# A change to a kernel

A Trainium2 kernel in Tile for eight cores. Each change is traced through the code before it is run; then its result is given, and at the end why.

## The inputs

From the reference program:

~~~python
kernel_name = 'mk_macaron_d1_jaxref_r8_ae60fc'
_drawn_inputs = setup_float32
def setup_float32(seed: int=0):
    np.random.seed(seed)
    _w = jnp.asarray
    def _L0_attn_setup():
        import jax, jax.numpy as jnp
        import numpy as np
        DIM = 128
        DIM_HEAD = 16
        HEADS = 8
        EPS = 1e-05
        def rms_norm(x, gamma):
            n = jnp.sqrt(jnp.sum(x * x, axis=-1, keepdims=True))
            return gamma * (x / jnp.maximum(n, 1e-12)) * x.shape[-1] ** 0.5
        def second_taylor_expansion(x):
            d = x.shape[-1]
            x0 = jnp.ones(x.shape[:-1] + (1,), dtype=x.dtype)
            x2 = jnp.einsum('...i,...j->...ij', x, x) * 0.5 ** 0.5
            x2 = x2.reshape(x.shape[:-1] + (d * d,))
            return jnp.concatenate([x0, x, x2], axis=-1)
        key = jax.random.key(0)
        ks = jax.random.split(key, 4)
        b, n = (4, 1024)
        dim_inner = DIM_HEAD * HEADS
        x = jax.random.normal(ks[0], (b, n, DIM), dtype=jnp.float32)
        gamma = jnp.ones((DIM,), dtype=jnp.float32)
        w_q = jax.random.normal(ks[1], (DIM, dim_inner), dtype=jnp.float32) * DIM ** (-0.5)
        w_kv = jax.random.normal(ks[2], (DIM, dim_inner * 2), dtype=jnp.float32) * DIM ** (-0.5)
        w_out = jax.random.normal(ks[3], (dim_inner, DIM), dtype=jnp.float32) * dim_inner ** (-0.5)
        return {'x': x, 'gamma': gamma, 'w_q': w_q, 'w_kv': w_kv, 'w_out': w_out}
    _L0_attn_in = _L0_attn_setup()
    def _L0_ffn_setup():
        import jax, jax.numpy as jnp
        import numpy as np
        D, H, O, E, TOPK = (128, 512, 128, 8, 2)
        B, L = (2, 256)
        ROUTE_SCALE = 1.0
        key = jax.random.key(0)
        ks = jax.random.split(key, 7)
        gb = float(np.sqrt(6.0 / (E + D)))
        return {'x': jax.random.normal(ks[0], (B, L, D), dtype=jnp.float32), 'gate_w': jax.random.uniform(ks[1], (E, D), jnp.float32, -gb, gb), 'gate_b': jnp.zeros((E,), jnp.float32), 'w1': jax.random.normal(ks[2], (E, D, H), jnp.float32) * 0.02, 'b1': jnp.zeros((E, H), jnp.float32), 'w2': jax.random.normal(ks[3], (E, H, O), jnp.float32) * 0.02, 'b2': jnp.zeros((E, O), jnp.float32)}
    _L0_ffn_in = _L0_ffn_setup()
    _d = {'L0_attn_x': _L0_attn_in['x'], 'L0_attn_gamma': _L0_attn_in['gamma'], 'L0_attn_w_q': _L0_attn_in['w_q'], 'L0_attn_w_kv': _L0_attn_in['w_kv'], 'L0_attn_w_out': _L0_attn_in['w_out'], 'L0_ffn_gate_w': _L0_ffn_in['gate_w'], 'L0_ffn_gate_b': _L0_ffn_in['gate_b'], 'L0_ffn_w1': _L0_ffn_in['w1'], 'L0_ffn_b1': _L0_ffn_in['b1'], 'L0_ffn_w2': _L0_ffn_in['w2'], 'L0_ffn_b2': _L0_ffn_in['b2']}
    _x0 = _d['L0_attn_x']
    _d['L0_attn_x'] = jax.random.normal(jax.random.fold_in(jax.random.key(0), 1), (8, 512, 128), dtype=_x0.dtype)
    del _x0
    return _d
def setup_float32(seed=0):
    import zlib
    import numpy as np
    out = dict(_drawn_inputs(seed))
    spreads = {'L0_attn_gamma': (1.0, 0.2),
     'L0_ffn_gate_b': (0.0, 0.8),
     'L0_ffn_b1': (0.0, 0.49),
     'L0_ffn_b2': (0.0, 0.1)}
    factors = {}
    for name, (base, spread) in spreads.items():
        noise = np.random.default_rng([zlib.crc32(name.encode()), seed]).standard_normal(out[name].shape)
        drawn = base * np.exp(spread * noise) if base else spread * noise
        out[name] = jnp.asarray(drawn.astype(out[name].dtype))
    for name, factor in factors.items():
        out[name] = (out[name] * factor).astype(out[name].dtype)
    return out
def setup_inputs():
    return {k: jnp.asarray(v).astype(jnp.bfloat16) for k, v in setup_float32(0).items()}
~~~

## The kernel

This version passes the check below. Parts that the changes do not touch are left out, as marked.

~~~python
import ml_dtypes
import numpy as np
import concourse.bass as bass
import concourse.tile as tile
from concourse import mybir
from concourse.ap import AP
BF = mybir.dt.bfloat16
F32 = mybir.dt.float32
ALU = mybir.AluOpType
ACTF = mybir.ActivationFunctionType
AX = mybir.AxisListType
ET = mybir.EngineType
E, D, H, O = 8, 128, 512, 128
NH, DH, NR = 8, 16, 9
C = 4
VW = DH + 1
NT, TR = 2, 64
TH = NH // NT
SW = TH * VW
NF = NR + 2
FOLD = (3, 4, 6, 7)
PARTS = ((6, 7, 8, NR, NR + 1), (0, 1, 2, 3, 4, 5))
def input_shard_spec():
    return {"L0_attn_x": (("core_a", "core_b", "hbm"), None, None)}
def _consts():
    ident = np.eye(128, dtype=np.float32)
# ... lines 27 to 31 left out
        mask[h * DH:(h + 1) * DH, :, h % TH, :] = 1.0 / 32.0
    mask[:, NR - 1] *= 0.5
    mask[:, NR] *= 8.0
    mask[:, NR + 1] = 1.0 / TR
    a = np.concatenate([ident, drop, mask.reshape(128, -1)], axis=1)
    return a.astype(ml_dtypes.bfloat16)
class Bank:
    def __init__(self, cls):
        self.cls, self.left, self.bank, self.writers, self.placed = cls, 0, None, [], None
        self.end = 0
        self.width = NT if cls == "o" else 1
    def f32(self, lo, hi, parts=128):
        return self.bank[0:parts, lo:hi]
    def bf(self, lo, hi, parts=128):
        return self.bank[0:parts, lo // 2:(hi + 1) // 2].bitcast(BF)
class Op:
    __slots__ = ("alts", "fn", "preds", "succs", "prio", "banks", "npred", "ends", "seq")
class Plan:
    CAPS = {"h": 4, "y": 3, "m": 3, "s": 2, "o": 2}
    def __init__(self):
        self.ops, self.writers = [], {}
        self.seq = 0
    def op(self, alts, fn, r=(), w=(), pw=(), pr=(), prio=None, bump=0):
        o = Op()
        o.alts, o.fn, o.succs = alts, fn, []
        o.banks = list(dict.fromkeys([*pw, *pr]))
        preds = []
        for k in r:
            preds += self.writers.get(k, [])
        for b in pr:
            preds += b.writers
        o.preds = list(dict.fromkeys(preds))
        for k in w:
            self.writers.setdefault(k, []).append(o)
        for b in pw:
            b.writers.append(o)
        for b in o.banks:
            b.left += 1
        self.seq += 1
        o.seq = self.seq
        o.prio = (self.seq if prio is None else prio) - bump
        o.npred = len(o.preds)
        for p in o.preds:
            p.succs.append(o)
        self.ops.append(o)
        return o
    @staticmethod
    def lat(a, b):
        if a == b:
            return {"PE": 0, "DVE": 125, "ACT": 140, "POOL": 105}.get(a, 60)
        if a == "DMA":
            return 0
        if a == "PE":
            return 205
        return 175 if b == "PE" else 145
    @staticmethod
    def rate(t):
        return 0.834 if t < 13650 else 0.4155 if t < 17070 else 0.5157
    def cost(self, eng, c, t):
        if eng != "PE":
            return c
        return c[1] * self.rate(t)
    @staticmethod
    def spots(bank_at, width):
        return [(max(bank_at[j] for j in range(i, i + width)), -i) for i in range(0, 8, width) if all(j in bank_at for j in range(i, i + width))]
    def run(self, t0, banks, psum):
        free = {"PE": t0, "DVE": t0, "ACT": t0, "POOL": 12500, "SP": t0}
        used = {k: 0 for k in self.CAPS}
        bank_at = {i: t0 for i in range(len(banks))}
        self.held = {i: [] for i in range(8)}
        ready, order = [], []
        for o in self.ops:
            if o.npred == 0:
                ready.append(o)
        while ready:
            cands = []
            for o in ready:
                new = [b for b in o.banks if b.bank is None]
                if new:
                    if used[new[0].cls] >= self.CAPS[new[0].cls]:
                        continue
                    spots = self.spots(bank_at, new[0].width)
                    if not spots:
                        continue
                    bt = min(spots)[0]
                for eng, (c, pen) in o.alts.items():
                    s = free.get(eng, t0)
                    for p in o.preds:
                        s = max(s, p.ends[1] + self.lat(p.ends[0], eng))
                    if new:
                        s = max(s, bt)
                    cands.append((s, pen, self.cost(eng, c, s), o, eng, c, new))
            best = None
            for s, pen, cc, o, eng, c, new in cands:
                k = s + pen
                for s2, pen2, _, o2, eng2, _, _ in cands:
                    if eng2 == eng and s < s2 + pen2 < s + 0.7 * cc and o2.prio < o.prio - 100 and len(o2.alts) == 1:
                        k = max(k, s2 + 1)
                if best is None or k < best[0][0] - 40 or (k <= best[0][0] + 40 and o.prio < best[0][1]):
                    best = ((k, o.prio), o, eng, c, s, new)
            if best is None:
                raise RuntimeError("plan deadlock")
            _, o, eng, c, s, new = best
            for b in new:
                _, i = min(self.spots(bank_at, b.width))
                i = -i
                for j in range(i, i + b.width):
                    del bank_at[j]
                b.since = s
                b.bank, b.placed = banks[i] if b.width == 1 else psum[:, i:i + b.width, :], i
                used[b.cls] += 1
            e = s + self.cost(eng, c, s)
            if eng != "DMA":
                free[eng] = e
            o.ends = (eng, e)
            order.append((s, len(order), o, eng))
            for b in o.banks:
                b.left -= 1
                b.end = max(b.end, e)
                if b.left == 0:
                    for j in range(b.placed, b.placed + b.width):
                        bank_at[j] = b.end + 190
                        self.held[j].append((b.since, b.end + 190))
                    used[b.cls] -= 1
            ready.remove(o)
            for q in o.succs:
                q.npred -= 1
                if q.npred == 0:
                    ready.append(q)
        order.sort(key=lambda v: (v[0], v[1]))
        return order
    def fillers(self, order, t0, until, make):
        pe = [(s, o.ends[1]) for s, _, o, eng in order if eng == "PE"]
        extra, t = [], t0
        for s, e in pe:
            if t >= until:
                break
            dur = 3 + 512 * self.rate(t)
            n = int((s - t - 60) / dur)
            if n > 0:
                idle = [i for i in range(8) if all(b <= t or a >= s for a, b in self.held[i])]
                if idle:
                    for j in range(n):
                        extra.append((t + j * dur, -1, make(idle[-1]), "PE"))
            t = max(t, e)
        return sorted(order + extra, key=lambda v: (v[0], v[1]))
def kernel(tc, ins, outs):
    nc = tc.nc
# ... lines 180 to 189 left out
    P = Plan()
    V = {"DVE": nc.vector, "POOL": nc.gpsimd, "ACT": nc.scalar}
    with tc.sbuf_pool(name="w", bufs=1) as wp, tc.psum_pool(name="ps", bufs=1) as pp:
        psum = pp.tile([128, 8, 512], F32, name="psum")
        banks = [psum[:, i, :] for i in range(8)]
        def sb(name, shape, dt=BF):
            return wp.tile(shape, dt, name=name)
# ... lines 197 to 220 left out
        vext = sb("vext", [128, C, NH, VW])
# ... lines 222 to 230 left out
        qT = sb("qT", [128, C, 128])
        kext = sb("kext", [128, C, NH, 2 * DH])
        klin = sb("klin", [128, C, NH, DH])
        phik = sb("phik", [128, C, NR, 128])
        phiq = sb("phiq", [128, C, NR, 128])
        sm_ = sb("smask", [128, NF, SW])
        s0 = sb("s0", [1, 1])
        on = sb("on", [128, C, NH, DH])
        oT = sb("oT", [128, C, 128])
        every = [sb("every01", [128, 8, 2, D])] + [sb(f"every{c}", [64, 8, 2 * D]) for c in (2, 3)]
        gbf = [sb(f"gbf{j}", [128, 2, 128]) for j in range(4)]
        nc.vector.memset(gw_sb[:], 0.0)
        nc.vector.memset(b2_sb[:], 0.0)
        for t in gbf:
            nc.gpsimd.memset(t[:], 0.0)
        nc.scalar.preload_act_table_set("natural_log_exp_and_others")
        w1v = w1[:, :, :].rearrange("e d h -> d e h")
        w2v = w2[:, :, :].rearrange("e (p k) o -> p e k o", k=4)
        def dma(q, dst, src, key, at):
            q.dma_start(out=dst, in_=src)
            P.op({"DMA": (0, 0)}, None, w=[key]).prio = at
            arrive[key] = at
        arrive = {}
        def loads(q, *items):
            for dst, src, key, at in items:
                dma(q, dst, src, key, at)
        parts = (slice(0, 1), slice(1, 3), slice(3, 5), slice(5, 8))
        w1l = [(w1r[:, sl, :], w1v[:, sl, :], f"w1r{i}", (12250, 13400, 15400, 18150)[i]) for i, sl in enumerate(parts)]
        w2l = [(w2_sb[:, sl], w2v[:, sl], f"w2{i}", (13800, 14600, 16950, 20050)[i]) for i, sl in enumerate(parts)]
        w1bl = {i: (w1b[0:127, 2 * i - 4:2 * i - 2, :], w1[e0:e0 + 2, D - 1, :].rearrange("(a e) h -> a e h", a=1).to_broadcast([127, 2, H]), f"w1b{i}", at) for i, e0, at in ((2, 3, 16150), (3, 6, 18900))}
        dma(nc.gpsimd, gw_sb[0:E, :], gw[:, :], "gw", 13400)
        loads(nc.sync, (x0[:, 0:2, :], x_in[:, 0:256, :].rearrange("b (p c) d -> p (b c) d", c=2), "x0a", 11020),
              (x0[:, 2:4, :], x_in[:, 256:512, :].rearrange("b (c p) d -> p (b c) d", c=2), "x0b", 11200),
              (w1_sb[127:128, :, :], b1[:, :].rearrange("(a e) h -> a e h", a=1), "b1", 11400), w2l[0], w1l[2], w1bl[2], w2l[2], w1l[3], w1bl[3], w2l[3])
        for c in range(C):
            P.writers[f"x0.{c}"] = P.writers["x0a" if c < 2 else "x0b"]
        dma(nc.gpsimd, gwT[127:128, 0, :], gb[:].rearrange("(a e) -> a e", a=1), "gb", 14300)
        loads(nc.scalar, (ca[:], ca_d[:, 0:256], "ca", 11350), w1l[0], w1l[1], w2l[1])
# ... lines 269 to 275 left out
        def grp_of(e):
            return 0 if e < 1 else 1 if e < 3 else 2 if e < 5 else 3
# ... lines 278 to 283 left out
        nc.gpsimd.memset(vext[:, :, :, DH:VW], 1.0)
        def pe(n, cols, fn, **k):
            P.op({"PE": ((n, cols), 0)}, lambda eng: fn(), **k)
        def dve(cost, fn, **k):
            P.op({"DVE": (cost, 0)}, lambda eng: fn(), **k)
        def act(cost, fn, **k):
            P.op({"ACT": (cost, 0)}, lambda eng: fn(), **k)
        def pool(cost, fn, **k):
            P.op({"POOL": (cost, 0)}, lambda eng: fn(), **k)
        def copy(eng, dst, src):
            if eng == "ACT":
                nc.scalar.copy(dst, src)
            else:
                V[eng].tensor_copy(dst, src)
        def stats(name, x, c):
            st, mv = sb(f"st{name}{c}", [128, 6], F32), sb(f"mv{name}{c}", [128, 2], F32)
            dve(202, lambda: nc.vector.bn_stats(st[:], x[:, c, :]), r=[f"{name}.{c}"], w=[f"st{name}{c}"])
            dve(75, lambda: nc.vector.bn_aggr(mv[:], st[:]), r=[f"st{name}{c}"], w=[f"mv{name}{c}"])
            return mv
        def transpose_to(src, srck, dst, dstk, c):
            b = Bank("m")
            pe(1, 128, lambda: nc.tensor.transpose(b.bf(0, 128), src, ident), r=[srck, "ca"], pw=[b])
            P.op({"DVE": (131, 0), "ACT": (158, 60)}, lambda eng: copy(eng, dst, b.bf(0, 128)), pr=[b], w=[dstk])
        def ln_ffn(i, xname, x, c):
            mv = stats(xname, x, c)
            rs = sb(f"rs{i}{c}", [128, 1], F32)
            act(188, lambda: nc.scalar.activation(rs[:], mv[:, 1:2], ACTF.Ln, bias=eps_t[:]), r=[f"mv{xname}{c}"], w=[f"rsl{i}{c}"])
            act(94, lambda: nc.scalar.activation(rs[:], rs[:], ACTF.Exp, scale=-0.5), r=[f"rsl{i}{c}"], w=[f"rs{i}{c}"])
            xn = xn_f[i]
            dve(256 if i else 223, lambda: nc.vector.tensor_scalar(xn[:, c, 0:D - 1], x[:, c, 0:D - 1], mv[:, 0:1], rs[:], ALU.subtract, ALU.mult), r=[f"rs{i}{c}", f"mv{xname}{c}"], w=[f"xn{i}{c}"])
            transpose_to(xn[:, c, :], f"xn{i}{c}", xT[i][:, c * 128:(c + 1) * 128], f"xT{i}{c}", c)
        def route(i, xname, x, cs):
            n, c0, c1 = len(cs), cs[0], cs[-1] + 1
            u = f"{i}{c0}"
            pl = Bank("m")
            def mm():
                for j, c in enumerate(cs):
                    o = pl.f32(j * E, (j + 1) * E)
                    xt = xT[i][:, c * 128:(c + 1) * 128]
                    nc.tensor.matmul(o, lhsT=xt, rhs=gwT[:, 0, :], start=True, stop=False)
                    nc.tensor.matmul(o, lhsT=xt, rhs=gwT[:, 1, :], start=False, stop=True)
            pe(2 * n, 60 * n, mm, r=[f"xT{i}{c}" for c in cs] + ["gwT", "gb"], pw=[pl])
            lg, t8, ex, em = (sb(f"{nm}{u}", [128, n, E], F32) for nm in ("lg", "t8", "ex", "em"))
            sm, gb_ = sb(f"sm{u}", [128, n, 1], F32), gbf[(c0 // 2 if i == 0 else c0)]
            dve(75, lambda: nc.vector.tensor_copy(lg[:], pl.f32(0, n * E).rearrange("p (n e) -> p n e", n=n)), pr=[pl], w=["lg" + u])
            def mx():
                for j in range(n):
                    nc.vector.max(t8[:, j, :], lg[:, j, :])
            dve(75 * n, mx, r=["lg" + u], w=["t8" + u])
            dve(75, lambda: nc.vector.tensor_tensor(ex[:], lg[:], t8[:, :, 0:1].to_broadcast([128, n, E]), ALU.subtract), r=["t8" + u], w=["exa" + u])
            act(105, lambda: nc.scalar.activation(ex[:], ex[:], ACTF.Exp), r=["exa" + u], w=["ex" + u])
            dve(75, lambda: nc.vector.tensor_tensor(em[:], lg[:], t8[:, :, 1:2].to_broadcast([128, n, E]), ALU.is_ge), r=["t8" + u], w=["ema" + u])
            dve(75, lambda: nc.vector.reduce_sum(sm[:, :, 0], ex[:], AX.X), r=["ex" + u], w=["sma" + u])
            dve(75, lambda: nc.vector.scalar_tensor_tensor(em[:], em[:], 0.5, ex[:], ALU.mult, ALU.mult), r=["ema" + u, "ex" + u], w=["em" + u])
            dve(75, lambda: nc.vector.reciprocal(sm[:], sm[:]), r=["sma" + u], w=["sm" + u])
            dve(75, lambda: nc.vector.tensor_tensor(gb_[:, 0:n, 0:E], em[:], sm[:].to_broadcast([128, n, E]), ALU.mult), r=["em" + u, "sm" + u], w=["gbf" + u])
            dve(75, lambda: nc.vector.tensor_tensor(g[i][:, c0:c1, :], em[:], sm[:].to_broadcast([128, n, E]), ALU.mult), r=["em" + u, "sm" + u], w=["g" + u])
            gT = sb(f"gT{u}", [128, n, 128])
            ptg, pb = Bank("m"), Bank("m")
            def tg():
                for j in range(n):
                    nc.tensor.transpose(ptg.bf(j * 128, (j + 1) * 128), gb_[:, j, :], ident)
            pe(n, 128 * n, tg, r=["gbf" + u, "ca"], pw=[ptg])
            dve(75 + 66 * n, lambda: nc.vector.tensor_copy(gT[:], ptg.bf(0, n * 128).rearrange("p (n t) -> p n t", n=n)), pr=[ptg], w=["gT" + u])
            def bb():
                for j in range(n):
                    nc.tensor.matmul(pb.f32(j * 128, (j + 1) * 128), lhsT=gT[:, j, :], rhs=b2_sb[:], start=True, stop=True)
            pe(n, 128 * n, bb, r=["gT" + u, "b2"], pw=[pb])
            dve(80 + 133 * n, lambda: nc.vector.tensor_tensor(acc[i][:, c0:c1, :], pb.f32(0, n * 128).rearrange("p (n o) -> p n o", n=n), x[:, c0:c1, :], ALU.add), pr=[pb], r=[f"{xname}.{c}" for c in cs], w=[f"acc{i}{c}" for c in cs])
            for c in cs:
                P.writers[f"g{i}{c}"] = P.writers["g" + u]
        def unit(i, c, e, ybank, j):
# ... lines 356 to 358 left out
            def l1():
                for k in range(4):
                    nc.tensor.matmul(hb.f32(k * 128, (k + 1) * 128), lhsT=w1e[:, k, :], rhs=xt, start=True, stop=True)
            pe(4, 512, l1, r=[f"xT{i}{c}", f"w1f{e}", "b1"], pw=[hb])
            h = hT[c][e]
            def relu(eng):
                src = hb.f32(0, 512).rearrange("p (k t) -> p k t", k=4)
                if eng == "ACT":
                    nc.scalar.activation(h[:], src, ACTF.Relu)
                else:
                    nc.vector.tensor_scalar(h[:], src, 0.0, None, ALU.max)
            P.op({"ACT": (478, 0), "DVE": (602, 150)}, relu, pr=[hb], w=[f"h{i}{c}{e}"])
            def l2():
                for k in range(4):
                    nc.tensor.matmul(ybank.f32(j * 128, (j + 1) * 128), lhsT=h[:, k, :], rhs=w2_sb[:, e, k, :], start=(k == 0), stop=(k == 3))
            pe(4, 512, l2, r=[f"h{i}{c}{e}", f"w2{grp_of(e)}"], pw=[ybank])
        def gate_pool(i, c, e0, yb, dst, dstk):
            t, a = yg[i][c][e0 // 4], acc[i]
            k = f"{i}{c}"
            u = f"{k}{e0}"
            gg = g[i][:, c, e0:e0 + 4].rearrange("p (e a) -> p e a", a=1).to_broadcast([128, 4, O])
            dve(602, lambda: nc.vector.tensor_tensor(t[:], yb.f32(0, 512).rearrange("p (e o) -> p e o", e=4), gg, ALU.mult), pr=[yb], r=["g" + k], w=["yga" + u])
            pool(623, lambda: nc.gpsimd.tensor_tensor(t[:, 0:2], t[:, 0:2], t[:, 2:4], ALU.add), r=["yga" + u], w=["ygb" + u])
            pool(383, lambda: nc.gpsimd.tensor_tensor(a[:, c, :], a[:, c, :], t[:, 0, :], ALU.add), r=["ygb" + u, "acc" + k], w=["acc" + k])
            pool(383, lambda: nc.gpsimd.tensor_tensor(dst, a[:, c, :], t[:, 1, :], ALU.add), r=["ygb" + u, "acc" + k], w=[dstk])
        def gate_chain(i, c, e, yb, j, dst, dstk):
            a = acc[i]
            k = f"{i}{c}"
            dve(263, lambda: nc.vector.scalar_tensor_tensor(dst, yb.f32(j * 128, (j + 1) * 128), g[i][:, c, e:e + 1], a[:, c, :], ALU.mult, ALU.add), pr=[yb], r=["g" + k, "acc" + k], w=[dstk])
        def ffn(i, cs, xout, name, split):
            e0 = 0
            for n in split:
                ys = {c: Bank("y") for c in cs}
                for j in range(n):
                    for c in cs:
                        unit(i, c, e0 + j, ys[c], j)
                for c in cs:
                    if n == 4 and c != C - 1:
                        fin_ = e0 == 4
                        gate_pool(i, c, e0, ys[c], xout[:, c, :] if fin_ else acc[i][:, c, :], f"{name}.{c}" if fin_ else f"acc{i}{c}")
                    else:
                        for j in range(n):
                            e = e0 + j
                            last = e == E - 1
                            gate_chain(i, c, e, ys[c], j, xout[:, c, :] if last else acc[i][:, c, :], f"{name}.{c}" if last else f"acc{i}{c}")
                e0 += n
        def attn_pre(c, seq_k, seq_q, last):
            P.seq = seq_k
            k = str(c)
            mv = stats("x1", x1, c)
            vv = sb(f"vv{c}", [128, 1], F32)
            xt = xTA[:, c * 128:(c + 1) * 128]
            if last:
                xc, xtc = sb("xc", [128, D]), sb("xtc", [128, 128])
                dve(196, lambda: nc.vector.tensor_scalar(xc[:], x1[:, c, :], mv[:, 0:1], None, ALU.subtract), r=["mvx1" + k], w=["xc" + k])
            dve(75, lambda: nc.vector.tensor_scalar(vv[:], mv[:, 1:2], 1e-29 / 128.0, None, ALU.max), r=["mvx1" + k], w=["vvb" + k])
            act(95, lambda: nc.scalar.activation(vv[:], vv[:], ACTF.Ln, scale=float(2.0 ** 50)), r=["vvb" + k], w=["vvc" + k])
            act(188, lambda: nc.scalar.activation(vv[:], vv[:], ACTF.Exp, scale=-0.5, bias=e50_t[:]), r=["vvc" + k], w=["vv" + k])
            if last:
                transpose_to(xc[:], "xc" + k, xtc[:], "xtc" + k, c)
            else:
                xtc = xTA[:, c * 128:(c + 1) * 128]
                dve(256, lambda: nc.vector.tensor_scalar(xnA[:, c, :], x1[:, c, :], mv[:, 0:1], vv[:], ALU.subtract, ALU.mult), r=["vv" + k], w=["xnA" + k])
                transpose_to(xnA[:, c, :], "xnA" + k, xt, "xTA" + k, c)
            b = Bank("m")
            def kv():
                nc.tensor.matmul(b.f32(0, 256), lhsT=xtc[:], rhs=wkv_g[:, 0:256], start=True, stop=True)
                nc.tensor.matmul(b.f32(384, 512), lhsT=xtc[:], rhs=wkv_g[:, 256:384], start=True, stop=True)
            pe(2, 384, kv, r=["xtc" + k if last else "xTA" + k, "wkv_g", "wkv_h"], pw=[b])
# ... lines 428 to 433 left out
            if last:
                act(357, lambda: nc.scalar.mul(kout, kin(), vv[:]), pr=[b], r=sc, w=["kext" + k])
                dve(202, lambda: nc.vector.tensor_scalar(vext[:, c, :, 0:DH], vin(), vv[:], None, ALU.mult), pr=[b], r=sc, w=["vext" + k])
            else:
                act(270, lambda: nc.scalar.copy(kout, kin()), pr=[b], w=["kext" + k])
                dve(202, lambda: nc.vector.tensor_copy(vext[:, c, :, 0:DH], vin()), pr=[b], w=["vext" + k])
            kc = kext[:, c]
            part = list(kc.ap[0])
            for name, r0, r1 in (("B", 6, NR), ("A", 1, 6)):
                n = r1 - r0
                in0 = AP(kc.tensor, kc.offset, [part, [0, n], [2 * DH, NH], [1, DH]])
                in1 = AP(kc.tensor, kc.offset + r0, [part, [1, n], [2 * DH, NH], [1, DH]])
                dst = phik[:, c, r0:r1].rearrange("p r (h i) -> p r h i", h=NH)
                cost = 70 + 66 * n
                P.op({"DVE": (cost, 0)} if c >= 2 else {"POOL": (90 + 250 * n, 0), "DVE": (cost, 700)}, lambda eng, dst=dst, in0=in0, in1=in1: V[eng].tensor_tensor(dst, in0, in1, ALU.mult), r=["kext" + k], w=[f"phik{name}{k}"])
            if last:
                dve(263, lambda: nc.vector.scalar_tensor_tensor(phk0, k2(), vv[:], kext[:, c, :, 0:DH], ALU.mult, ALU.mult), r=["kext" + k], pr=[b], w=["phikA" + k])
            else:
                dve(208, lambda: nc.vector.tensor_tensor(phk0, k2(), kext[:, c, :, 0:DH], ALU.mult), r=["kext" + k], pr=[b], w=["phikA" + k])
            pool(230, lambda: nc.gpsimd.tensor_copy(klin[:, c], kext[:, c, :, 0:DH]), r=["kext" + k], w=["klin" + k])
            P.seq = seq_q
            if last:
                dve(163, lambda: nc.vector.tensor_scalar(xnA[:, c, :], xc[:], vv[:], None, ALU.mult), r=["vv" + k, "xc" + k], w=["xnA" + k])
                transpose_to(xnA[:, c, :], "xnA" + k, xt, "xTA" + k, c)
            qb = Bank("m")
            pe(1, 128, lambda: nc.tensor.matmul(qb.f32(0, 128), lhsT=wqs[:, 0].rearrange("p h i -> p (h i)"), rhs=xt, start=True, stop=True), r=["xTA" + k, "wqs"], pw=[qb])
            act(158, lambda: nc.scalar.copy(qT[:, c, :], qb.f32(0, 128)), pr=[qb], w=["qT" + k])
            act(158, lambda: nc.scalar.activation(phiq[:, c, 0, :], qb.f32(0, 128), ACTF.Square), pr=[qb], w=["phiq" + k])
            for half in range(2):
                hb = Bank("m")
                def qs(half=half, hb=hb):
                    for r in range(4):
                        nc.tensor.matmul(hb.f32(r * 128, (r + 1) * 128), lhsT=wqs[:, 1 + half * 4 + r].rearrange("p h i -> p (h i)"), rhs=xt, start=True, stop=True)
                pe(4, 512, qs, r=["xTA" + k, "wqs"], pw=[hb])
                act(478, lambda half=half, hb=hb: nc.scalar.activation(phiq[:, c, 1 + half * 4:5 + half * 4, :], hb.f32(0, 512).rearrange("p (r t) -> p r t", r=4), ACTF.Square), pr=[hb], w=["phiq" + k])
        pgt, pg = Bank("m"), Bank("m")
        for c in (0, 1):
            ln_ffn(0, "x0", x0, c)
        pe(1, 128, lambda: nc.tensor.transpose(pgt.bf(0, 128), gw_sb[:], ident), r=["gw", "ca"], pw=[pgt])
        dve(70, lambda: nc.vector.tensor_copy(gw_t[:], pgt.bf(0, E)), pr=[pgt], w=["gw_t"])
        pe(1, 60, lambda: nc.tensor.matmul(pg.f32(0, E), lhsT=drop, rhs=gw_t[:], start=True, stop=True), r=["gw_t", "ca"], pw=[pg])
        dve(70, lambda: nc.vector.tensor_copy(gwT[0:127, 0, :], pg.f32(0, E, 127)), pr=[pg], w=["gwTa"])
        dve(70, lambda: nc.vector.tensor_tensor(gwT[0:127, 1, :], pg.f32(0, E, 127), gwT[0:127, 0, :], ALU.subtract), pr=[pg], r=["gwTa"], w=["gwT"])
        def fold(e):
            if e in FOLD:
                P.op({"DVE": (340, 0), "POOL": (1110, 0)}, lambda eng: V[eng].tensor_tensor(w1_sb[0:127, e, :], w1r[0:127, e, :], w1b[0:127, FOLD.index(e), :], ALU.subtract), r=[f"w1r{grp_of(e)}", f"w1b{grp_of(e)}"], w=[f"w1f{e}"])
                return
            b = Bank("h")
            pe(1, 512, lambda: nc.tensor.matmul(b.f32(0, 512), lhsT=drop, rhs=w1r[:, e, :], start=True, stop=True), r=[f"w1r{grp_of(e)}", "ca"], pw=[b])
            P.op({"ACT": (478, 0), "DVE": (602, 0)}, lambda eng: copy(eng, w1_sb[0:127, e, :], b.f32(0, 512, 127)), pr=[b], w=[f"w1f{e}"])
        fold(0)
        fold(1)
        P.seq += 100
        base = P.seq
        route(0, "x0", x0, (0, 1))
        for e in range(2, E):
            fold(e)
        P.seq = base - 90
        ffn(0, (0, 1), x1, "x1", (4, 4))
        P.seq = base + 300
        for c in (2, 3):
            ln_ffn(0, "x0", x0, c)
        route(0, "x0", x0, (2, 3))
        pool(894, lambda: nc.gpsimd.tensor_scalar(wkv_g[:, 0:256], wkvr[:], gam[:, 0:1], None, ALU.mult), r=["wkvr", "gam"], w=["wkv_g"])
        wk3 = wkv_g[:, 0:128].rearrange("p (h i) -> p h i", h=NH)
        dve(200, lambda: nc.vector.reduce_sum(ksum[:, :, 0], wk3, AX.X), r=["wkv_g"], w=["ksum"])
        dve(230, lambda: nc.vector.scalar_tensor_tensor(wkv_g[:, 256:384].rearrange("p (h i) -> p h i", h=NH), wk3, 2.0, ksum[:].to_broadcast([128, NH, DH]), ALU.mult, ALU.subtract), r=["ksum"], w=["wkv_h"])
        wqa = wqr[:, :, :]
        wpart = list(wqa.ap[0])
        win0 = AP(wqa.tensor, wqa.offset, [wpart, [0, NR - 1], [2 * DH, NH], [1, DH]])
        win1 = AP(wqa.tensor, wqa.offset + 1, [wpart, [1, NR - 1], [2 * DH, NH], [1, DH]])
        pool(500, lambda: nc.gpsimd.tensor_scalar(wqr[:, :, DH:2 * DH], wqr[:, :, 0:DH], gam[:, 0:1], None, ALU.mult), r=["wqr", "gam"], w=["wqg"])
        pool(500, lambda: nc.gpsimd.tensor_copy(wqr[:, :, 0:DH], wqr[:, :, DH:2 * DH]), r=["wqg"], w=["wqr2"])
        pool(300, lambda: nc.gpsimd.tensor_copy(wqs[:, 0], wqr[:, :, 0:DH]), r=["wqr2"], w=["wqs"])
        pool(2300, lambda: nc.gpsimd.tensor_tensor(wqs[:, 1:NR], win0, win1, ALU.add), r=["wqr2"], w=["wqs"])
        P.seq = base + 400
        ffn(0, (2,), x1, "x1", (4, 4))
        P.seq = base + 450
        ffn(0, (3,), x1, "x1", (2, 2, 2, 1, 1))
        attn_pre(0, base + 520, base + 900, False)
        attn_pre(1, base + 540, base + 920, False)
        attn_pre(2, base + 560, base + 940, False)
        attn_pre(3, base - 100, base + 700, True)
        P.seq = base + 800
        vx = [vext[:, c].rearrange("p h e -> p (h e)") for c in range(C)]
        sbk = [Bank("s"), Bank("s")]
        def state(c):
            def st(fs, bk):
                for j, r in enumerate(fs):
                    if r < NR:
                        lhs = phik[:, c, r, :]
                    elif r == NR:
                        lhs = klin[:, c].rearrange("p h i -> p (h i)")
                    else:
                        lhs = ones[:, 0:128]
                    for q in range(NT):
                        rows = slice(TR * q, TR * q + TR)
                        nc.tensor.matmul(bk.bank[rows, j * SW:(j + 1) * SW], lhsT=lhs[:, rows], rhs=vx[c][:, q * SW:(q + 1) * SW],
                                         start=(c == 0 and j == 0), stop=(c == C - 1), tile_position=(0, TR * q), skip_group_check=True)
            for i, (fs, bk) in enumerate(zip(PARTS, sbk)):
                need = [f"phikB{c}", f"klin{c}"] if i == 0 else [f"phikA{c}"]
                pe(len(fs), len(fs) * SW, lambda fs=fs, bk=bk: st(fs, bk), r=[*need, f"vext{c}", f"st{i}"], w=[f"st{i}"] if c == 0 else [], pw=[bk])
        for c in range(C):
            state(c)
        for i, (fs, bk) in enumerate(zip(PARTS, sbk)):
            n, f0 = len(fs), fs[0]
            dst = sm_[:, f0:f0 + n, :]
            dve(75 + 71 * n, lambda n=n, f0=f0, bk=bk, dst=dst: nc.vector.tensor_tensor(dst, bk.f32(0, n * SW).rearrange("p (r s) -> p r s", r=n), mask[:, f0:f0 + n, :], ALU.mult), pr=[bk], r=["mask"], w=[f"sm{i}"])
        def attn_out(cs):
            po = Bank("o")
            u = str(cs[0])
            for j, c in enumerate(cs):
                for i, fs in enumerate(PARTS):
                    def mm(j=j, c=c, i=i, fs=fs):
                        for r in fs:
                            lhs = phiq[:, c, r, :] if r < NR else qT[:, c, :] if r == NR else ones[:, 0:128]
                            for q in range(NT):
                                rows = slice(TR * q, TR * q + TR)
                                nc.tensor.matmul(po.bank[:, q, j * SW:(j + 1) * SW], lhsT=lhs[rows], rhs=sm_[rows, r, :],
                                                 start=(r == PARTS[0][0]), stop=(r == PARTS[1][-1]), tile_position=(TR * q, 0), skip_group_check=True)
                    pe(len(fs), len(fs) * SW, mm, r=[f"phiq{c}", f"qT{c}", f"sm{i}", "oc" + u], w=["oc" + u], pw=[po])
            n = len(cs)
            dn = sb(f"dn{u}", [128, NT, n, TH, 1], F32)
            pv = lambda: po.bank[:, :, 0:n * SW].rearrange("p q (h e) -> p q h e", e=VW)
            dv = dn[:].rearrange("p q c h a -> p q (c h) a")
            dve(90, lambda: nc.vector.tensor_scalar(dv, pv()[:, :, :, DH:VW], 1e-5, None, ALU.max), pr=[po], w=["dna" + u])
            dve(110, lambda: nc.vector.reciprocal(dn[:], dn[:]), r=["dna" + u], w=["dn" + u])
            for j, c in enumerate(cs):
                dve(200, lambda j=j, c=c: nc.vector.tensor_tensor(on[:, c].rearrange("p (q h) e -> p q h e", q=NT), pv()[:, :, TH * j:TH * (j + 1), 0:DH], dn[:, :, j].to_broadcast([128, NT, TH, DH]), ALU.mult), pr=[po], r=["dn" + u], w=[f"on{c}"])
            for c in cs:
                attn_proj(c)
        def attn_proj(c):
            k = str(c)
            transpose_to(on[:, c].rearrange("p h i -> p (h i)"), "on" + k, oT[:, c, :], "oT" + k, c)
            pf = Bank("m")
            pe(1, 128, lambda: nc.tensor.matmul(pf.f32(0, 128), lhsT=oT[:, c, :], rhs=wo_sb[:], start=True, stop=True), r=["oT" + k, "wo"], pw=[pf])
            dve(210, lambda: nc.vector.tensor_tensor(x2[:, c, :], pf.f32(0, 128), x1[:, c, :], ALU.add), pr=[pf], w=[f"x2.{c}"])
        hold = {}
        def send(c):
            k = f"fin.{c}"
            dst = every[0][:, :, c] if c < 2 else every[c - 1][:]
            how = "R p f -> S p R f" if c < 2 else "R (p a) f -> S p R (a f)"
            def go(eng):
                cc = hold["cc"]
                cc.remote_dma_broadcast_einops(dst, fin[:, c, :], remote_sem=cc.sems[c], repeat=how, sizes=None if c < 2 else {"a": 2})
            P.op({"POOL": (520, 0)}, go, r=[k], w=[f"sent{c}"])
            def store(eng):
                cc = hold["cc"]
                cc.wait_inc(cc.sems[c], 16, acquire=[dst])
                if c == 0:
                    return
                if c == 1:
                    nc.sync.dma_start(out=out[:, 0:256, :].rearrange("b (p c) d -> p b (c d)", c=2), in_=every[0][:].rearrange("p b c d -> p b (c d)"))
                else:
                    nc.sync.dma_start(out=out[:, c * 128:(c + 1) * 128, :].rearrange("b (p a) d -> p b (a d)", a=2), in_=dst)
            P.op({"SP": (2000, 0)}, store, r=[f"sent{c}"])
        for cs in ((0,), (1,), (2, 3)):
            P.seq = 2000 + 60 * cs[0]
            attn_out(cs)
            for c in cs:
                P.seq = 2020 + 60 * c
                ln_ffn(1, "x2", x2, c)
                route(1, "x2", x2, (c,))
        for c in range(C):
            P.seq = 2030 + 100 * c
            ffn(1, (c,), fin, "fin", ((4, 4), (4, 4), (2, 2, 2, 2), (2, 2, 1, 1, 1, 1))[c])
            send(c)
        for o in P.ops:
            if o.fn is None:
                o.ends = ("DMA", o.prio)
                for q in o.succs:
                    q.npred -= 1
        P.ops = [o for o in P.ops if o.fn is not None]
        order = P.run(9400, banks, psum)
        class Dummy:
            def __init__(self, i):
                self.fn = lambda eng: nc.tensor.matmul(banks[i], lhsT=ones[:, 0:128], rhs=ones[:], start=True, stop=True)
        order = P.fillers(order, 9400, 60000, Dummy)
        with tc.collective(replica_groups=[list(range(8))], shared_outs=[e[:] for e in every], sems=C) as cc:
            hold["cc"] = cc
            with tc.manual_schedule(engines={ET.PE, ET.Activation, ET.DVE, ET.Pool, ET.SP}):
                for _, _, o, eng in order:
                    o.fn(eng)
~~~

## The check

Each version is built for the chip and then run in the instruction-level simulator with its race detector on. The run must end, and the outputs must be finite and agree with the reference within bounds. A version can fail by a data race, a semaphore race, a deadlock, NaN or inf, wrong values, a read of memory that it has not written, or a refusal by the build. The simulator fills memory that was never written with NaN and refuses most reads of bytes that still belong to an earlier tile. Tile gives a tile its slot at its first write; tiles of one tag take their slots in the order in which the code first writes them, while other ready work may be reordered; a deadlock over slots is found when the kernel is built.

## Change 1, to the kernel above

~~~diff
--- before.py
+++ after.py
@@ -35,6 +35,23 @@
     mask[:, NR + 1] = 1.0 / TR
     a = np.concatenate([ident, drop, mask.reshape(128, -1)], axis=1)
     return a.astype(ml_dtypes.bfloat16)
+ORDER = """
+40' 7 8 9 0 110 111 10 1 2 3 112 113 117 118 119 120 41' 19 20 11 12 44' 142 4 5 13 6 14 15 121 21 22 114 139 16 17 18 38 39' 49 50 122 123 46 47 55
+23 24 25 26 28 115 52 58 186 187' 143 144 51 116' 149 150' 146 48 59 60 61 62' 124 125 126 129 127 56 57 53 54 27 30 29 31 32 147 178 179 64 65 152
+153' 42 43 81 82 78 79' 67 68 63 87 88' 128 131 34 35 194 195 84 85 155 156 69 90 91 66 80 93 94 45 99 96 97 33 74 75 70 71 130 132 133 36 37 76 72 77
+73 86 92 140 141 134 83 98 102 103 135 100 101 89 162 171 172 136 137 138 95 106 165 166' 196 154 181 182' 180 163 164 202 203 151 104 105 210 211 212
+213 214 167 197 189 190 107 108 109 232 233 234 235 236 183 184 185 204 145 157 168 148 158 191 159 160 161 188 192 193 173 169 170 174 175 176 177
+198 199 200 201 206 207 208 215 216 217' 218 228 219 224 229 222 221 225 227 230 205 237 238 209 276 277 278 279 254 239 282 283' 247 248 255 256 257
+220 223 240 242 241 246 245 243' 250 244 258 259 280 281 291 249 284 286 285 289 260 290 287 251 292 293' 252 253 294 296 295 261 262 274 264 263 265
+268 266 275 267 272 273 269 271 270 297 298 231 301 303 307 305 302 306 304 288 308 299 300 309 373 342 310 343 374 375 376 344 345 346 347 348' 349
+377 378 379 381 380 385 386' 387 350 351 352 353 382 383 388 411 354 355 356 357' 473 486 358 412 413 414 384 389 390 391 392 474 492 493 415 416 417'
+476 477 483 484 487' 488 393 394 359 360 361 363 395 470 471' 362 364 365 366 367 368 467 468 504 505 517 518 396 397 398 401 399 400 402 403 404 405
+406 494 489 490 472 512 513 478 369 370 501 502 469 418 419 420 423 421 485 407 408 491 495 496 509 510 475 479 480 506 409 410 371 372 481 482 497
+498 499 500 503 507 508 520 521 422 424 425 528 529 543 544 514 511 515 538 525 526 535 546 426 427 428 429 519 516 522 430 431 432 536 537 527 530
+539 540 547 548 551 552 563 564 555 556 545 559 560 523 524 553 531 532 557 533 534 541 542 549 550 561 554 558 562 565 566 567 568 226 311 312 313
+314 315 316 317' 318 319 320 321 322 323 324 325 326 436 439 327 433 437 442 443 458 444 440 459 441 328 329 332 330 331 455 460 333 335 452 453 454
+334 336 338 339 340 341 337 449 450 451 438 434 456' 457 461 462 435 445 446 447 448 463 464 465 466
+"""
 class Bank:
     def __init__(self, cls):
         self.cls, self.left, self.bank, self.writers, self.placed = cls, 0, None, [], None
@@ -45,15 +62,13 @@
     def bf(self, lo, hi, parts=128):
         return self.bank[0:parts, lo // 2:(hi + 1) // 2].bitcast(BF)
 class Op:
-    __slots__ = ("alts", "fn", "preds", "succs", "prio", "banks", "npred", "ends", "seq")
+    __slots__ = ("alts", "fn", "preds", "succs", "prio", "banks", "ends", "tiles")
 class Plan:
-    CAPS = {"h": 4, "y": 3, "m": 3, "s": 2, "o": 2}
     def __init__(self):
         self.ops, self.writers = [], {}
-        self.seq = 0
-    def op(self, alts, fn, r=(), w=(), pw=(), pr=(), prio=None, bump=0):
+    def op(self, alts, fn, r=(), w=(), pw=(), pr=(), tiles=False):
         o = Op()
-        o.alts, o.fn, o.succs = alts, fn, []
+        o.alts, o.fn, o.tiles = alts, fn, tiles
         o.banks = list(dict.fromkeys([*pw, *pr]))
         preds = []
         for k in r:
@@ -67,12 +82,6 @@
             b.writers.append(o)
         for b in o.banks:
             b.left += 1
-        self.seq += 1
-        o.seq = self.seq
-        o.prio = (self.seq if prio is None else prio) - bump
-        o.npred = len(o.preds)
-        for p in o.preds:
-            p.succs.append(o)
         self.ops.append(o)
         return o
     @staticmethod
@@ -87,62 +96,32 @@
     @staticmethod
     def rate(t):
         return 0.834 if t < 13650 else 0.4155 if t < 17070 else 0.5157
-    def cost(self, eng, c, t):
-        if eng != "PE":
-            return c
-        return c[1] * self.rate(t)
-    @staticmethod
-    def spots(bank_at, width):
-        return [(max(bank_at[j] for j in range(i, i + width)), -i) for i in range(0, 8, width) if all(j in bank_at for j in range(i, i + width))]
     def run(self, t0, banks, psum):
         free = {"PE": t0, "DVE": t0, "ACT": t0, "POOL": 12500, "SP": t0}
-        used = {k: 0 for k in self.CAPS}
         bank_at = {i: t0 for i in range(len(banks))}
         self.held = {i: [] for i in range(8)}
-        ready, order = [], []
-        for o in self.ops:
-            if o.npred == 0:
-                ready.append(o)
-        while ready:
-            cands = []
-            for o in ready:
-                new = [b for b in o.banks if b.bank is None]
-                if new:
-                    if used[new[0].cls] >= self.CAPS[new[0].cls]:
-                        continue
-                    spots = self.spots(bank_at, new[0].width)
-                    if not spots:
-                        continue
-                    bt = min(spots)[0]
-                for eng, (c, pen) in o.alts.items():
-                    s = free.get(eng, t0)
-                    for p in o.preds:
-                        s = max(s, p.ends[1] + self.lat(p.ends[0], eng))
-                    if new:
-                        s = max(s, bt)
-                    cands.append((s, pen, self.cost(eng, c, s), o, eng, c, new))
-            best = None
-            for s, pen, cc, o, eng, c, new in cands:
-                k = s + pen
-                for s2, pen2, _, o2, eng2, _, _ in cands:
-                    if eng2 == eng and s < s2 + pen2 < s + 0.7 * cc and o2.prio < o.prio - 100 and len(o2.alts) == 1:
-                        k = max(k, s2 + 1)
-                if best is None or k < best[0][0] - 40 or (k <= best[0][0] + 40 and o.prio < best[0][1]):
-                    best = ((k, o.prio), o, eng, c, s, new)
-            if best is None:
-                raise RuntimeError("plan deadlock")
-            _, o, eng, c, s, new = best
-            for b in new:
-                _, i = min(self.spots(bank_at, b.width))
-                i = -i
-                for j in range(i, i + b.width):
-                    del bank_at[j]
-                b.since = s
-                b.bank, b.placed = banks[i] if b.width == 1 else psum[:, i:i + b.width, :], i
-                used[b.cls] += 1
-            e = s + self.cost(eng, c, s)
-            if eng != "DMA":
-                free[eng] = e
+        order, small = [], False
+        for word in ORDER.split():
+            o = self.ops[int(word.strip("'"))]
+            eng = list(o.alts)[word.endswith("'")]
+            c = o.alts[eng][0]
+            s = free[eng]
+            for p in o.preds:
+                s = max(s, p.ends[1] + self.lat(p.ends[0], eng))
+            for b in o.banks:
+                if b.bank is None:
+                    w = b.width
+                    s0, i = min((max(bank_at[j] for j in range(i, i + w)), -i) for i in range(0, 8, w) if all(j in bank_at for j in range(i, i + w)))
+                    i, s = -i, max(s, s0)
+                    for j in range(i, i + w):
+                        del bank_at[j]
+                    b.bank, b.placed, b.since = banks[i] if w == 1 else psum[:, i:i + w, :], i, s
+            if eng == "PE":
+                e = s + c[1] * self.rate(s) + (110 if o.tiles != small else 0)
+                small = o.tiles
+            else:
+                e = s + c
+            free[eng] = e
             o.ends = (eng, e)
             order.append((s, len(order), o, eng))
             for b in o.banks:
@@ -152,14 +131,7 @@
                     for j in range(b.placed, b.placed + b.width):
                         bank_at[j] = b.end + 190
                         self.held[j].append((b.since, b.end + 190))
-                    used[b.cls] -= 1
-            ready.remove(o)
-            for q in o.succs:
-                q.npred -= 1
-                if q.npred == 0:
-                    ready.append(q)
-        order.sort(key=lambda v: (v[0], v[1]))
-        return order
+        return sorted(order, key=lambda v: (v[0], v[1]))
     def fillers(self, order, t0, until, make):
         pe = [(s, o.ends[1]) for s, _, o, eng in order if eng == "PE"]
         extra, t = [], t0
@@ -248,9 +220,7 @@
         w2v = w2[:, :, :].rearrange("e (p k) o -> p e k o", k=4)
         def dma(q, dst, src, key, at):
             q.dma_start(out=dst, in_=src)
-            P.op({"DMA": (0, 0)}, None, w=[key]).prio = at
-            arrive[key] = at
-        arrive = {}
+            P.op({"DMA": (0, 0)}, None, w=[key]).ends = ("DMA", at)
         def loads(q, *items):
             for dst, src, key, at in items:
                 dma(q, dst, src, key, at)
@@ -402,8 +372,7 @@
                             last = e == E - 1
                             gate_chain(i, c, e, ys[c], j, xout[:, c, :] if last else acc[i][:, c, :], f"{name}.{c}" if last else f"acc{i}{c}")
                 e0 += n
-        def attn_pre(c, seq_k, seq_q, last):
-            P.seq = seq_k
+        def attn_pre(c, last):
             k = str(c)
             mv = stats("x1", x1, c)
             vv = sb(f"vv{c}", [128, 1], F32)
@@ -451,7 +420,6 @@
             else:
                 dve(208, lambda: nc.vector.tensor_tensor(phk0, k2(), kext[:, c, :, 0:DH], ALU.mult), r=["kext" + k], pr=[b], w=["phikA" + k])
             pool(230, lambda: nc.gpsimd.tensor_copy(klin[:, c], kext[:, c, :, 0:DH]), r=["kext" + k], w=["klin" + k])
-            P.seq = seq_q
             if last:
                 dve(163, lambda: nc.vector.tensor_scalar(xnA[:, c, :], xc[:], vv[:], None, ALU.mult), r=["vv" + k, "xc" + k], w=["xnA" + k])
                 transpose_to(xnA[:, c, :], "xnA" + k, xt, "xTA" + k, c)
@@ -483,14 +451,10 @@
             P.op({"ACT": (478, 0), "DVE": (602, 0)}, lambda eng: copy(eng, w1_sb[0:127, e, :], b.f32(0, 512, 127)), pr=[b], w=[f"w1f{e}"])
         fold(0)
         fold(1)
-        P.seq += 100
-        base = P.seq
         route(0, "x0", x0, (0, 1))
         for e in range(2, E):
             fold(e)
-        P.seq = base - 90
         ffn(0, (0, 1), x1, "x1", (4, 4))
-        P.seq = base + 300
         for c in (2, 3):
             ln_ffn(0, "x0", x0, c)
         route(0, "x0", x0, (2, 3))
@@ -506,15 +470,12 @@
         pool(500, lambda: nc.gpsimd.tensor_copy(wqr[:, :, 0:DH], wqr[:, :, DH:2 * DH]), r=["wqg"], w=["wqr2"])
         pool(300, lambda: nc.gpsimd.tensor_copy(wqs[:, 0], wqr[:, :, 0:DH]), r=["wqr2"], w=["wqs"])
         pool(2300, lambda: nc.gpsimd.tensor_tensor(wqs[:, 1:NR], win0, win1, ALU.add), r=["wqr2"], w=["wqs"])
-        P.seq = base + 400
         ffn(0, (2,), x1, "x1", (4, 4))
-        P.seq = base + 450
         ffn(0, (3,), x1, "x1", (2, 2, 2, 1, 1))
-        attn_pre(0, base + 520, base + 900, False)
-        attn_pre(1, base + 540, base + 920, False)
-        attn_pre(2, base + 560, base + 940, False)
-        attn_pre(3, base - 100, base + 700, True)
-        P.seq = base + 800
+        attn_pre(0, False)
+        attn_pre(1, False)
+        attn_pre(2, False)
+        attn_pre(3, True)
         vx = [vext[:, c].rearrange("p h e -> p (h e)") for c in range(C)]
         sbk = [Bank("s"), Bank("s")]
         def state(c):
@@ -532,7 +493,7 @@
                                          start=(c == 0 and j == 0), stop=(c == C - 1), tile_position=(0, TR * q), skip_group_check=True)
             for i, (fs, bk) in enumerate(zip(PARTS, sbk)):
                 need = [f"phikB{c}", f"klin{c}"] if i == 0 else [f"phikA{c}"]
-                pe(len(fs), len(fs) * SW, lambda fs=fs, bk=bk: st(fs, bk), r=[*need, f"vext{c}", f"st{i}"], w=[f"st{i}"] if c == 0 else [], pw=[bk])
+                pe(len(fs), len(fs) * SW, lambda fs=fs, bk=bk: st(fs, bk), r=[*need, f"vext{c}", f"st{i}"], w=[f"st{i}"] if c == 0 else [], pw=[bk], tiles=True)
         for c in range(C):
             state(c)
         for i, (fs, bk) in enumerate(zip(PARTS, sbk)):
@@ -551,7 +512,7 @@
                                 rows = slice(TR * q, TR * q + TR)
                                 nc.tensor.matmul(po.bank[:, q, j * SW:(j + 1) * SW], lhsT=lhs[rows], rhs=sm_[rows, r, :],
                                                  start=(r == PARTS[0][0]), stop=(r == PARTS[1][-1]), tile_position=(TR * q, 0), skip_group_check=True)
-                    pe(len(fs), len(fs) * SW, mm, r=[f"phiq{c}", f"qT{c}", f"sm{i}", "oc" + u], w=["oc" + u], pw=[po])
+                    pe(len(fs), len(fs) * SW, mm, r=[f"phiq{c}", f"qT{c}", f"sm{i}", "oc" + u], w=["oc" + u], pw=[po], tiles=True)
             n = len(cs)
             dn = sb(f"dn{u}", [128, NT, n, TH, 1], F32)
             pv = lambda: po.bank[:, :, 0:n * SW].rearrange("p q (h e) -> p q h e", e=VW)
@@ -588,21 +549,13 @@
                     nc.sync.dma_start(out=out[:, c * 128:(c + 1) * 128, :].rearrange("b (p a) d -> p b (a d)", a=2), in_=dst)
             P.op({"SP": (2000, 0)}, store, r=[f"sent{c}"])
         for cs in ((0,), (1,), (2, 3)):
-            P.seq = 2000 + 60 * cs[0]
             attn_out(cs)
             for c in cs:
-                P.seq = 2020 + 60 * c
                 ln_ffn(1, "x2", x2, c)
                 route(1, "x2", x2, (c,))
         for c in range(C):
-            P.seq = 2030 + 100 * c
             ffn(1, (c,), fin, "fin", ((4, 4), (4, 4), (2, 2, 2, 2), (2, 2, 1, 1, 1, 1))[c])
             send(c)
-        for o in P.ops:
-            if o.fn is None:
-                o.ends = ("DMA", o.prio)
-                for q in o.succs:
-                    q.npred -= 1
         P.ops = [o for o in P.ops if o.fn is not None]
         order = P.run(9400, banks, psum)
         class Dummy:
~~~

### Trace

1. The diff, hunk by hunk.
- `ORDER`: a constant list of operation numbers. A trailing `'` picks the second engine.
- `Op`/`Plan.op`: `prio`, `npred` and `seq` go and `tiles` comes. `r`, `w`, `pw` and `pr` still build `preds`.
- `CAPS`, `cost`, `spots` and the ready loop go. `run` walks `ORDER`, places PSUM banks by `min(...)`, and sorts by start time.
- `dma`: sets `.ends = ("DMA", at)` directly, and `arrive` goes.
- `attn_pre` loses its sequence arguments, and the `P.seq` lines go.
- `state` and `attn_out` pass `tiles=True`, which affects only the time model.
- `send`/`store`, the `every` buffers and `cc.sems` are untouched, but `ORDER` now sets their sequence.

2. Numbering. `P.ops` is filtered of DMA entries before `run`, so numbers count the other operations only. Parts of `attn_pre`, `unit` and setup are left out; no operation is assumed there.
- `ln_ffn` c0 is 0-6 and c1 is 7-13, gate weights 14-18, folds 19-22, `route` 23-37, folds 38-45.
- `ffn(0,(0,1))` is 46-109, `ln_ffn` 110-123, `route` 124-138, weights 139-145.
- `ffn` for c2 is 146-177 and for c3 178-209.
- `attn_pre` is 210-231, 232-253, 254-275 and 276-300.
- States are 301-308, mask products 309-310.
- Attention and routing: c0 311-341, c1 342-372, c2 and c3 373-432.
- Final `ffn` plus send: c0 433-466, c1 467-500, c2 501-534, c3 535-568.
Does the numbering agree with the quote marks? 40' and 41' are folds 3 and 4, which have POOL second. 243' is `phikB1`, which has DVE second. 283', 293', 317' and 417' are transpose copies with ACT second. The last number, 568, is the largest in `ORDER`. The marks fit.

3. DMA entries. Does any operation read `.ends` before it is set? DMA entries get it in `dma`. Others get it as `run` reaches them. Spot checks: 40' needs DMA keys only; 7, 8, 9 follow the stats chain; 311 (needs `qT0` from 226) comes just after 226. These close by the list itself.

4. Banks. Can `min()` find no free bank? Operation 225 opens `qb` for c0, and 226 is its last reader. 226 stands after 568, so one bank stays held from 225 into the tail of the list. At 373 the held banks are that `qb` and the second "s" bank (309 has just released the first). They block at most two aligned pairs, leaving two: 373 takes one and 342 the other. Around 545-553 the held ones are `qb`, two y banks of c2, two of c3, and a transient h bank, six in all. No exhaustion appears at these peaks.

5. Bank reuse in time. A new user has `s = max(s, s0)` with `s0 = b.end + 190`, and the sort is by `s`, so every old access is emitted before the new first write. Writers of one bank are all PE, whose `free` is monotone. Dummy matmuls use banks whose `held` intervals avoid the whole gap, and every bank is released by the end, so `held` is complete.

6. State order. `ORDER` has 301 303 307 305, so c3 with `stop=True` precedes c2. Is that a lost sum? `start` occurs only in c0, and each later one reads `st{i}`, written by c0. The Trainium skill's PSUM page says the last-matmul flag has no observable effect, and 309 has all four writers as preds. The sum is complete, and `skip_group_check=True` is set.

7. Attention. In `attn_out((2,3))` both chunks share a bank per `q`. The key `oc2` chains 373, 374, 375, 376, so the second chunk's `start` finds the first group finished. The two row tiles go to `po.bank[:, q, ...]`, different banks. Sound.

8. Sends and stores. `ORDER` contains `498 499 500 503`, then `533 534`, then `567 568 226 311 ...`, and ends `464 465 466`. So POOL issues send c1 (499), c2 (533), c3 (567), then c0 (465). SP issues store 500 (c1), 534, 568, then 466 (c0). Does time sorting restore c0 first? 465 starts at `s = free["POOL"]` or later, after 567 was placed. 466 starts at `free["SP"]` or later, after 568. Each engine's `free` only grows, so the sorted order keeps 499 before 465 and 500 before 466.

9. What does store 500 read? Its wait is `cc.wait_inc(cc.sems[c], 16, acquire=[dst])` with c = 1 and `dst = every[0][:, :, 1]`. Then it issues
`nc.sync.dma_start(out=out[:, 0:256, :]..., in_=every[0][:]...)`,
which reads both halves of `every[0]`, chunk 0 included. For c = 0, `store` only waits and returns; that wait used to protect half 0, provided it came earlier on SP. Its only recorded dependency is `r=[f"sent{c}"]`, so nothing in `preds` ties 500 to 466 or 465.

10. Is there another order? Semaphore `sems[0]` is awaited only in 466, later on SP. At 500 the local core has not even run `attn_out((0,))`, since 226 and 311 come in the tail. Every core runs the same list. The bytes `every[0][:, :, 0]` on core A are written by eight cores' `remote_dma_broadcast_einops` for c = 0. A local dependency could hold back A's own send behind A's output DMA, but core B's send of chunk 0 waits for nothing that A's output DMA signals. A's read and B's remote write therefore touch the same SBUF bytes without order. The DMA page of the Trainium skill leaves a completion semaphore as the only order between DMAs, and the semaphore awaited here counts chunk 1.

11. Consequence in values. At 500 the half has probably not been written yet, so it holds the NaN fill and `out` rows for chunk 0 would carry it. Nothing stores them again, since 466 issues no DMA. The same fault can thus show as an unordered pair, as an unwritten read, or as NaN.

12. Remaining places. Stores 534 and 568 read `every[1]` and `every[2]` after their own `sems[2]` and `sems[3]`, whole-buffer `dst` in each case. No wait cycle arises, as every core runs the same list and each store's wait counts only sends that come earlier in it.

13. Forecast. The number list respects recorded dependencies, but drops the unrecorded one that chunk 0's wait must precede chunk 1's combined store. The fault is certain on every schedule. The race detector is the likeliest to name it, as a local DMA read against remote writes in `every[0]`; an unwritten-read or NaN report is the alternative.

Verdict before the run: it fails with a data race (chance of passing: 4 in 100).

### Result

The version read memory that it had not written, or went out of bounds.

~~~text
concourse.bass_interp.WorkerFailure: Worker process crashed during simulation: 1 (exit code 1), 2 (exit code 1), 3 (exit code 1), 4 (exit code 1), 5 (exit code 1), 6 (exit code 1), 7 (exit code 1), 8 (exit code 1)
Worker 1 raised RuntimeError: Attempt to read data for sbuf tensor every01_193 (id: 91) accessed memory that's partially uninitialized
(The other workers' errors are in this exception's `raised`, and on stderr.)
~~~

## Trying a fix

Steps 9 to 11 found this fault. `every01_193` is the tile `every[0]` on Worker 1, and its "partially uninitialized" part is half 0, which store 500 reads before send 465. Store 466 comes last in `ORDER`, so the combined output DMA belongs there; stores 534 and 568 need no change.

~~~diff
--- before.py
+++ after.py
@@ -542,7 +542,7 @@
                 cc = hold["cc"]
                 cc.wait_inc(cc.sems[c], 16, acquire=[dst])
+                if c == 1:
+                    return
                 if c == 0:
-                    return
-                if c == 1:
                     nc.sync.dma_start(out=out[:, 0:256, :].rearrange("b (p c) d -> p b (c d)", c=2), in_=every[0][:].rearrange("p b c d -> p b (c d)"))
                 else:
~~~

Store 500 now only declares chunk 1's count. Store 466 declares chunk 0's count and then reads both halves, so its DMA waits for `sems[1]` and `sems[0]`, 16 each. No tile, bank or semaphore is added, and no peer's send waits for the DMA. The remaining risk is an ordering fault elsewhere in `ORDER` that the crash hid; the recorded keys make that unlikely. Chance of passing: 90 in 100.

The patched version passed the check.

The run confirms that moving the combined DMA to the c = 0 store clears the failure; the patched version was not run on a chip. The patch cures the fault: the DMA follows both declarations and waits for both counts. It gives up no part of the change, but still rests on `ORDER` keeping 466 behind 500, with no recorded key between them. Stores 534 and 568 need nothing.

## Why change 1 failed

`cc.wait_inc`, as called here, executes nothing; it holds this core's later accesses to the acquired buffers. Before the change, no key tied the two stores either: the `P.seq = 2030 + 100 * c` priorities favoured chunk 0, which likely kept its declaration first. A chip would be harmed (not run): nothing holds the DMA until chunk 0 lands, so stale bytes would go to `out`.

The trace in hindsight. Steps 8 to 11 reached the cause; step 13 ranked its symptom wrongly: "The race detector is the likeliest to name it". Step 10 had already written that the core "has not even run `attn_out((0,))`" at 500, and step 11 that half 0 "has probably not been written yet". With chunk 0's whole tail still to compute on all eight cores, the unwritten read comes first; the NaN of step 11 never gets as far as `out`.

Step 10 also treats the wait as one standing "later on SP", and step 9 as one that protects by being "earlier on SP". It holds no engine: what counts is whether the declaration precedes the read in emission. The patched version meets this condition: 466 still comes last, and the read now follows both declarations.

To carry over. When a change can move the order of emission, check each read of a shared receive buffer that spans several chunks: every chunk's `wait_inc` must be declared before that read is emitted, and if one is not, ask whether the bytes are written at all by then before forecasting a race.
